# A change to a kernel

A Trainium2 kernel in raw Bass. Each change is traced through the code before it is run; then its result is given, and at the end why.

## The inputs

From the reference program:

~~~python
kernel_name = 'mk_hybrid_d1_jaxref_r8_d49a73'
~~~

The reference program's inputs, by name, type and shape:

~~~text
L0_attn_a_x: float32 [1, 1024, 256]
L0_attn_a_Wq: float32 [256, 256]
L0_attn_a_bq: float32 [256]
L0_attn_a_Bq: float32 [16, 256]
L0_attn_a_Aq: float32 [256, 16]
L0_attn_a_Wk: float32 [256, 256]
L0_attn_a_bk: float32 [256]
L0_attn_a_Bk: float32 [16, 256]
L0_attn_a_Ak: float32 [256, 16]
L0_attn_a_Wv: float32 [256, 256]
L0_attn_a_bv: float32 [256]
L0_attn_a_Bv: float32 [16, 256]
L0_attn_a_Av: float32 [256, 16]
L0_attn_a_Wo: float32 [256, 256]
L0_attn_a_bo: float32 [256]
L0_attn_a_Bo: float32 [16, 256]
L0_attn_a_Ao: float32 [256, 16]
L0_attn_b_Wqkv: float32 [256, 16, 48]
L0_attn_b_bqkv: float32 [16, 48]
L0_attn_b_Wout: float32 [16, 16, 256]
L0_attn_b_bout: float32 [256]
L0_ffn_w1: float32 [1024, 256]
L0_ffn_b1: float32 [1024]
L0_ffn_w2: float32 [256, 1024]
L0_ffn_b2: float32 [256]
~~~

## The kernel

This version passes the check below. Parts that the changes do not touch are left out, as marked.

~~~python
from contextlib import ExitStack
import concourse.bass as bass
from concourse import mybir
F32 = mybir.dt.float32
BF16 = mybir.dt.bfloat16
F16 = mybir.dt.float16
U32 = mybir.dt.uint32
ALU = mybir.AluOpType
ACT = mybir.ActivationFunctionType
AX_X = mybir.AxisListType.X
P = 128
T, D, H, HD, RANK, FF = 1024, 256, 16, 16, 16, 1024
TT = T // P
PAIRS = TT // 2
DC = D // P
FC = FF // P
HC = P // HD
G = 4
NG = H // G
HALF = T // 2
NU = NG * 2
# ... lines 22 to 25 left out
STEPS = TT * G
SHIFT_AT = 23
RING_USES = (STEPS + 1) // 3
FILLS = G * TT // 2
LEAD = 7
LORA_SCALE = 8.0 / RANK
SCALE = HD ** -0.5
EPS = 1e-5
NEG = -1e9
WQ_EPS = 1e-8
X_SCALE = 2048.0
K_, Q_, V_, O_ = range(4)
PAIR_BANKS = (0, 2)
# ... lines 39 to 45 stand in the diff
    yield ("at",)
    for m in range(4):
        yield ("wt", m)
        yield ("lnt", 0, m)
    for i in range(EARLY_ITEMS):
        yield ("proj", i)
def beside_max_pass():
# ... lines 53 to 143 stand in the diff
    for e in [*events, *tail_events()]:
        of[e] = count.get(e[0], 0)
        count[e[0]] = of[e] + 1
    return of
def ring_place(s, last):
    return s + (s >= SHIFT_AT and not last)
def ring_fills(place, i):
    return (place - i) // len(SCORE_BANKS) + 1
class Banks:
# ... lines 153 to 155 left out
    def claim(self, key, bank):
        self.of[key] = (bank, self.count[bank])
        self.count[bank] += 1
def plan_banks():
    banks = Banks()
    for n, key in enumerate([*setup_order(), *beside_max_pass()]):
        banks.claim(key, SETUP_BANKS[n % len(SETUP_BANKS)])
    base = list(banks.count)
    for b in PAIR_BANKS:
        banks.count[b] += NU * FILLS // 2
# ... lines 166 to 173 stand in the diff
    number = numbered()
    events = list(tail_events())
    norms = [e for e in number if e[0] == "norm"]
    kparts_dram = nc.dram_tensor("k_parts", [NPART, DC, P, T], BF16, kind="Internal").ap()
    qparts_dram = nc.dram_tensor("q_parts", [NPART, 2, DC, P, HALF], BF16, kind="Internal").ap()
    with ExitStack() as ctx:
        def sb(name, shape, dt=F32):
            return ctx.enter_context(nc.sbuf_tensor(name, shape, dt))
        def sem(name):
            return ctx.enter_context(nc.semaphore(name))
        x_res = sb("x_res", [P, TT, D])
        xn = sb("xn", [P, 2, 2, D])
        xT = sb("xT", [P, DC, T])
        w_nat = sb("w_nat", [P, 4, DC, D])
        wT = sb("wT", [P, 4, DC, D])
        a_all = sb("a_all", [P, DC, 4, 32])
        b_all = sb("b_all", [P, D])
        aT = sb("aT", [P, D])
# ... lines 192 to 195 left out
        o_un = parts[:, 0:8192].bitcast(F32).rearrange("p (g t) -> p g t", g=NG)
# ... lines 197 to 199 left out
        k_group = pack[:, 0:16384].rearrange("p (g j t) -> p g j t", g=NG, j=G)
        q_group = pack[:, 16384:32768].rearrange("p (s g j t) -> p s g j t", s=2, g=NG, j=G)
        g_parts = pack[:, 0:24576].rearrange("p (a f t) -> p a f t", a=NPART, f=FC)
        g_full = pack[:, 24576:28672].bitcast(F32).rearrange("p (r t) -> p r t", r=4)
        qkv_rooms = wT[:, 0:3, :, :].rearrange("p m c d -> p (m c d)")
        qkv = [room.rearrange("p (h n) -> p h n", h=H)
               for room in (qkv_rooms[:, 0:768], qkv_rooms[:, 768:1536],
                            cut[:, :, :].rearrange("p a t -> p (a t)")[:, 0:768])]
        v_sb = sb("v_sb", [P, TT, H, HD])
        x12 = v_sb[:, :, :, :].rearrange("p t h d -> p (t h d)").bitcast(F16).rearrange("p (n c t) -> p n c t", n=2, c=DC)
        v_slot = sb("v_slot", [P, 2, TT, G, 32])
        pbuf = sb("pbuf", [P, 2, G, HALF])
        pflat = pbuf[:, :, :, :].rearrange("p a g t -> p (a g t)")
        prod = pflat[:, 0:3072].rearrange("p (r n) -> p r n", r=3)
# ... lines 214 to 217 left out
        probs = late[:, 1024:1536].rearrange("p (r i j) -> p r i j", r=2, i=H)
        s_raw = sb("s_raw", [P, 2, H, H])
        w_out = sb("w_out", [P, DC, D])
        wqkv = w_nat[:, 0:3, :, :].rearrange("p m c d -> p (m c d)").rearrange("p (c n) -> p c n", c=DC)
        bqkv = sb("bqkv", [1, H * 3 * HD])
        w1_nat = sb("w1_nat", [P, FC, D])
        w2_nat = sb("w2_nat", [P, DC, FF])
        w1T = w1_nat[:, 0:4, :].rearrange("p f d -> p (f d)").bitcast(F16).rearrange("p (c f) -> p c f", c=DC)
        w2T = w2_nat[:, 0:1, :].rearrange("p c f -> p (c f)").bitcast(BF16).rearrange("p (f d) -> p f d", f=FC)
        tern1 = sb("tern1", [P, FC, D], BF16)
# ... lines 228 to 236 left out
        b1_col = sb("b1_col", [P, FC])
        rows = sb("rows", [P, 3, D])
        bv_row = sb("bv_row", [1, D])
        stats = sb("stats", [P, TT, 6])
        mv = sb("mv", [P, TT, 2])
        rstd = sb("rstd", [P, TT])
# ... lines 243 to 245 left out
        mx = sb("mx", [P, 2, G * TT // 2])
        mrest = sb("mrest", [P, G * TT // 2])
# ... lines 248 to 292 left out
        g_rest = sem("g_rest")
        g2_ready = sem("g2_ready")
        g3_ready = sem("g3_ready")
        products = sem("products")
        reduced = sem("reduced")
        shifted = sem("shifted")
        exped = sem("exped")
# ... lines 300 to 308 left out
        def is_filled(eng, key):
            b, n = uses[key]
            eng.wait_ge(filled[b], n + 1)
            return ps[:, b, :]
        def is_drained(eng, key):
            b, n = uses[key]
            eng.wait_ge(drained[b], n + 1)
        def fill_sem(key):
            return filled[uses[key][0]]
        def drain_sem(key):
            return drained[uses[key][0]]
        def factors(t, quad, out):
            nj, i = 4 * quad + 4, slice(4 * quad, 4 * quad + 4)
            shape = [P, 4, nj, HD]
            in0 = qkv[t % 3][:, i, 0:HD].unsqueeze(2).broadcast_to(shape)
            in1 = qkv[t % 3][:, 0:nj, HD:2 * HD].unsqueeze(1).broadcast_to(shape)
# ... lines 325 to 327 left out
        def _(sp):
# ... lines 329 to 335 left out
            for n, name in enumerate(("L0_attn_a_bo", "L0_ffn_b2", "L0_attn_b_bout")):
                sp.dma_start(rows[:, n, :], bass.AP(a[name].tensor, 0, [[0, P], [1, D]])).then_inc(rows_in, 16)
# ... lines 338 to 352 left out
            def pack_k(n, c, h0, nh, done):
                sp.wait_ge(parts_out[n], 16)
                at = kparts_dram[0:1, c:c + 1, :, :].offset + h0 * T
                for row, first, count in ((0, 0, 3), (3, 0, 3), (6, 0, 1)):
                    src = bass.AP(kparts_dram.tensor, at + first * DC * P * T,
# ... lines 358 to 360 left out
            def pack_q(n, c, s, h0, nh, done):
                sp.wait_ge(parts_out[n], 16)
                at = qparts_dram[0:1, s:s + 1, c:c + 1, :, :].offset + h0 * HALF
                for row, part, count in ((0, 0, 3), (3, 1, 3), (6, 2, 1)):
                    src = bass.AP(qparts_dram.tensor, at + part * 2 * DC * P * HALF,
# ... lines 366 to 369 left out
            pack_k(0, 0, 0, G, k_packed[0])
            store_q(1, 0, 0)
            pack_q(1, 0, 0, 0, G, q_packed[0])
            store_q(2, 0, 1)
            pack_q(2, 0, 1, 0, HC, q_packed[1])
            pack_k(0, 0, G, G, k_packed[1])
            pack_q(1, 0, 0, G, G, q_packed[2])
# ... lines 377 to 382 left out
            def land_shift(g, qh, u):
                if isinstance(u, int) and u == 0:
                    is_drained(sp, ("shift",))
                else:
                    i = SHIFT_AT % len(SCORE_BANKS)
                    b = SCORE_BANKS[i]
                    sp.wait_ge(drained[b], u * RING_USES + (base[b] + ring_fills(SHIFT_AT, i) - RING_USES))
                n = G * TT // 2
                for j in range(NPART):
                    sp.dma_start(q_rows[ROWS + j:ROWS + j + 1, qh, bass.ds(g * G, G), :]
# ... lines 393 to 395 left out
            with sp.Fori(0, NG - 1) as g:
                land_shift(g, 1, g * 2 + 1)
                land_shift(g + 1, 0, g * 2 + 2)
            land_shift(NG - 1, 1, NU - 1)
            ov = a["out"].rearrange("o (t p) d -> (o p) t d", p=P)
            for p in range(PAIRS):
                for t in (2 * p, 2 * p + 1):
                    is_drained(sp, ("y", 1, t))
# ... lines 404 to 406 left out
        def _(pool):
# ... lines 408 to 422 left out
            def inverse_deviations(k, p):
                pool.wait_ge(stats_ready, number["var", k, p] + 1)
                pool.tensor_tensor(rstd[:, 2 * p:2 * p + 2], rstd[:, 2 * p:2 * p + 2], minus_half[:, :], ALU.pow) \
                    .then_inc(rstd_ready, 1)
            def add_bias(r, p):
                pool.wait_ge(xn_ready, number["norm", r, p] + 1)
# ... lines 429 to 451 left out
                add_bias(0, p)
            is_drained(pool, ("wsum",))
            for n, (w, tern) in enumerate(((w1_nat, tern1), (w2_nat, tern2))):
                wf = w[:, :, :].rearrange("p c d -> p (c d)")
                tf = tern[:, :, :].rearrange("p c d -> p (c d)")
                for c in range(4):
                    v = slice(512 * c, 512 * c + 512)
                    link(pool.tensor_scalar(below[:, :], wf[:, v], thr[:, n, 1:2], None, ALU.is_lt))
                    link(pool.tensor_scalar(above[:, :], wf[:, v], thr[:, n, 0:1], None, ALU.is_gt))
# ... lines 461 to 473 stand in the diff
                pool.tensor_tensor(out, in0, in1, ALU.mult).then_inc(products, 1)
                made[0] += 1
            for e in events:
                if e[0] == "var":
# ... lines 478 to 488 stand in the diff
            for m, name in ((K_, "Wk"), (Q_, "Wq")):
                act.dma_start(w_nat[:, m, :, :],
                              a[f"L0_attn_a_{name}"].rearrange("(c p) d -> p c d", p=P)).then_inc(w_in[m], 16)
            act.wait_ge(ab_padded, 1)
            for m, n in ((K_, "k"), (Q_, "q"), (V_, "v"), (O_, "o")):
                act.dma_start(a_all[:, :, m, 0:RANK], a[f"L0_attn_a_A{n}"].rearrange("(c p) r -> p c r", p=P)) \
                    .then_inc(ab_in, 16)
                act.dma_start(b_all[32 * m:32 * m + RANK, :], a[f"L0_attn_a_B{n}"]).then_inc(ab_in, 16)
            for n, name in enumerate(("bk", "bq")):
# ... lines 498 to 504 left out
            is_filled(act, ("at",))
            act.mul(aT[:, :], bank(("at",))[:, 0:D], LORA_SCALE).then_inc(drain_sem(("at",)), 1)
            def evacuate_lnt(k, p):
                src = is_filled(act, ("lnt", k, p)).rearrange("p (c t) -> p c t", c=DC)
                act.copy(xT[:, :, 256 * p:256 * p + 256], src).then_inc(drain_sem(("lnt", k, p)), 1)
            for m in range(4):
                key = ("wt", m)
                src = is_filled(act, key)
                if m in (K_, Q_):
                    for c in range(DC):
                        ins = act.copy(wT[:, m, c, :].rearrange("p (f d h) -> p f d h", f=DC, d=HD),
                                       src[:, D * c:D * c + D].rearrange("p (f h d) -> p f d h", f=DC, h=HC))
                else:
                    ins = act.copy(wT[:, m, :, :], src.rearrange("p (c n) -> p c n", c=DC))
                ins.then_inc(drain_sem(key), 1)
# ... lines 520 to 524 left out
            act.mul(kq_bias[:, 1, :], kq_bias[:, 1, :], SCALE).then_inc(bias_scaled, 1)
            act.wait_ge(bias_scaled, 1)
            def project_out(i):
                m, c, s = ITEMS[i]
                key = ("proj", i)
                src = is_filled(act, key)
# ... lines 531 to 533 left out
                scale = 1.0 if m == K_ else SCALE
                bias = kq_bias[:, 0 if m == K_ else 1, c:c + 1]
                act.activation(cut[:, i % 2, :], src, ACT.Identity, bias=bias, scale=scale)
                act.activation(first, src, ACT.Identity, bias=bias, scale=scale).then_inc(drain_sem(key), 1)
            for i in range(EARLY_ITEMS):
                project_out(i)
            for key in beside_max_pass():
                if key[0] == "proj":
                    project_out(key[1])
                if key[0] == "v":
                    src = is_filled(act, key)
                    act.copy(v_sb[:, key[1], :, :], src[:, 0:D].rearrange("p (h d) -> p h d", h=H)).then_inc(drain_sem(key), 1)
# ... lines 546 to 553 left out
            def copy_shift(u):
                if isinstance(u, int) and u == 0:
                    key = ("shift",)
                    src = is_filled(act, key)[:, 0:P // 2].bitcast(BF16)
                    act.copy(m_rows[:, :], src).then_inc(drain_sem(key), 1)
                    return
                i = SHIFT_AT % len(SCORE_BANKS)
                b = SCORE_BANKS[i]
                act.wait_ge(filled[b], u * RING_USES + (base[b] + ring_fills(SHIFT_AT, i) - RING_USES))
                act.copy(m_rows[:, :], ps[:, b, 0:P // 2].bitcast(BF16)).then_inc(drained[b], 1)
            def evacuate_pv(g, qh, u):
                act.wait_ge(filled[PV_BANK], base[PV_BANK] + u + 1)
                act.copy(o_un[:, bass.ds(g, 1), HALF * qh:HALF * qh + HALF].rearrange("p g t -> p (g t)"),
                         ps[:, PV_BANK, :]).then_inc(drained[PV_BANK], 1)
            def exp_tile(u, s):
                c, j = divmod(s, G)
                place = ring_place(s, isinstance(u, int) and u == NU - 1)
                i = place % len(SCORE_BANKS)
                b = SCORE_BANKS[i]
                act.wait_ge(filled[b], base[b] + u * RING_USES + ring_fills(place, i))
                if j == 0 and not (isinstance(u, int) and u == 0 and c < 2):
                    if c == 1:
                        act.wait_ge(filled[PV_BANK], base[PV_BANK] + u)
# ... lines 577 to 590 stand in the diff
            for t in range(TT):
                is_drained(act, ("v", t))
            act.wait_ge(pads, 1)
            for qh in (0, 1):
                act.copy(v_slot[:, qh, :, :, 0:HD], v_sb[:, :, 0:G, :]).then_inc(v_slot_ready, 1)
            copy_shift(0)
            act.wait_ge(parts_out[4], 16)
            act.wait_ge(parts_out[5], 16)
            for s in range(G):
                exp_tile(0, s)
            with act.Fori(0, NG - 1) as g:
# ... lines 602 to 616 stand in the diff
                act.copy(oT[:, number[key] % 2, :, :], is_filled(act, key)[:, 0:D].rearrange("p (c t) -> p c t", c=DC)) \
                    .then_inc(drain_sem(key), 1)
            def first_x_part(k, p):
                src = is_filled(act, ("lnt", k, p)).rearrange("p (c t) -> p c t", c=DC)
                act.mul(x12[:, 0, :, 256 * p:256 * p + 256], src, X_SCALE).then_inc(x1_ready, 1)
            def gelu(key):
                _, r, s, f = key
                src = is_filled(act, key)
                n = number[key]
                if n >= 4:
                    act.wait_ge(g3_ready, n - 3)
                act.activation(g_full[:, n % 4, :], src, ACT.Gelu, bias=b1_col[:, f:f + 1])
# ... lines 629 to 660 stand in the diff
            def link(ins):
                steps[0] += 1
                ins.then_inc(dve_step, 1)
                dve.wait_ge(dve_step, steps[0])
            dve.memset(m_parts[:, :], 0.0)
            link(dve.memset(a_all[:, :, :, :].rearrange("p c m r -> p (c m r)"), 0.0))
            dve.memset(b_all[:, :], 0.0).then_inc(ab_padded, 1)
            def variances(k, p):
                if k == 0:
# ... lines 670 to 680 left out
            def normalise(k, p):
                n = number["norm", k, p]
                dve.wait_ge(rstd_ready, number["var", k, p] + 1)
                if n >= 2:
                    is_filled(dve, ("lnt", *norms[n - 2][1:]))
# ... lines 686 to 695 left out
            def middle_part(i):
# ... lines 697 to 700 left out
                is_drained(dve, ("proj", i))
# ... lines 702 to 705 left out
            n_max = G * TT // 2
# ... lines 707 to 731 left out
            src = is_filled(dve, ("wsum",))
            dve.tensor_scalar(thr[:, :, 0], src[:, 0:2], 0.5 / (FF * D), 0.5 * WQ_EPS, ALU.mult, ALU.max)
            dve.tensor_scalar(thr[:, :, 1], src[:, 0:2], -0.5 / (FF * D), -0.5 * WQ_EPS, ALU.mult, ALU.min) \
                .then_inc(drain_sem(("wsum",)), 1)
# ... lines 736 to 742 left out
            with dve.Fori(0, NG - 1) as g:
# ... lines 744 to 747 left out
            unit_max(NU - 2, 1)
            def residual(r, t, key):
                dve.wait_ge(bias_added, 2 * number["norm", r, t // 2] + t % 2 + 1)
                src = is_filled(dve, key)
                dve.tensor_tensor(x_res[:, t, :], src[:, 0:D], x_res[:, t, :], ALU.add).then_inc(drain_sem(key), 1)
                if t % 2 == 1 and r < 3:
                    is_drained(dve, key)
            def divide(key):
                t = key[1]
                src = is_filled(dve, key).rearrange("p (h n) -> p h n", h=H)
                link(dve.reciprocal(rsum[:, t % 2, :], src[:, :, HD]))
                n = number["o", "a", t]
                if n >= 2:
                    is_filled(dve, outs[n - 2])
                dve.tensor_tensor(o_norm[:, n % 2, :].rearrange("p (h n) -> p h n", h=H), src[:, :, 0:HD],
                                  rsum[:, t % 2, :].unsqueeze(2).broadcast_to([P, H, HD]), ALU.mult) \
                    .then_inc(drain_sem(key), 1)
            def second_x_part(k, p):
                key = ("lnt", k, p)
                is_filled(dve, key)
                dve.wait_ge(x1_ready, x12_pairs.index(key) + 1)
                v = slice(256 * p, 256 * p + 256)
                dve.scalar_tensor_tensor(out=x12[:, 1, :, v], in0=bank(key).rearrange("p (c t) -> p c t", c=DC),
                                         scalar=X_SCALE, in1=x12[:, 0, :, v], op0=ALU.mult, op1=ALU.subtract) \
# ... lines 772 to 781 stand in the diff
                    slot = prod[:, taken[0] % 3, :]
                    taken[0] += 1
                    dve.wait_ge(products, taken[0])
                    _, _, terms = factors(t, quad, slot)
                    dve.tensor_reduce(dst, terms, AX_X, ALU.add).then_inc(reduced, 1)
                    return
                in0, in1, terms = factors(t, quad, prod_own[quad])
                link(dve.tensor_tensor(terms, in0, in1, ALU.mult))
                ins = dve.tensor_reduce(dst, terms, AX_X, ALU.add)
                if quad == 0:
                    link(ins)
            def soften(t):
                dve.wait_ge(reduced, taken[0])
                p = probs[:, t % 2, :, :]
                link(dve.tensor_tensor(p, s_raw[:, t % 2, :, :], causal[:, :, :], ALU.add))
                link(dve.tensor_reduce(hmax[:, :], p, AX_X, ALU.max))
                dve.tensor_tensor(p, p, hmax[:, :].unsqueeze(2).broadcast_to([P, H, H]), ALU.subtract).then_inc(shifted, 1)
            def head_outputs(t):
                w = probs[:, t % 2, :, :]
                dve.wait_ge(exped, t + 1)
                dve.tensor_reduce(v_sum[:, :], qkv[t % 3][:, :, 2 * HD:3 * HD].rearrange("p j d -> p d j"), AX_X, ALU.add)
                link(dve.tensor_reduce(hsum[:, :], w, AX_X, ALU.add))
                link(dve.reciprocal(hsum[:, :], hsum[:, :]))
                link(dve.tensor_tensor(w, w, hsum[:, :].unsqueeze(2).broadcast_to([P, H, H]), ALU.mult))
                link(dve.tensor_reduce(w_sum[:, :], w, AX_X, ALU.add))
                n = number["o", "b", t]
                is_filled(dve, outs[n - 2])
                dve.tensor_tensor(o_norm[:, n % 2, :].rearrange("p (h n) -> p h n", h=H),
                                  w_sum[:, :].unsqueeze(2).broadcast_to([P, H, HD]),
                                  v_sum[:, :].unsqueeze(1).broadcast_to([P, H, HD]), ALU.mult).then_inc(divided, 1)
            outs = [e for e in events if e[0] == "o"]
            x12_pairs = [e for e in events if e[0] == "lnt" and e[1] != 2]
# ... lines 814 to 840 stand in the diff
            def lora_a_transposed(key):
                pe.wait_ge(consts, 2)
                pe.wait_ge(ab_in, 16 * 8)
                out = to_fill(pe, key)
                for c in range(DC):
                    ins = pe.transpose(out[:, P * c:P * c + P], a_all[:, c, :, :].rearrange("p m r -> p (m r)"), ident[:, :])
                ins.then_inc(fill_sem(key), 1)
            def merged_weight(key):
                m = key[1]
                if m == 0:
                    is_drained(pe, ("at",))
# ... lines 852 to 854 left out
                for c in range(DC):
                    pe.matmul(out[:, D * c:D * c + D], b_all[r, P * c:P * c + P], aT[r, :], start=True, stop=False)
                    for o in range(DC):
                        ins = pe.matmul(out[:, D * c + P * o:D * c + P * o + P], w_nat[:, m, o, P * c:P * c + P],
                                        ident[:, :], start=False, stop=(o == DC - 1))
                ins.then_inc(fill_sem(key), 1)
            def transpose_pair(key):
                _, k, p = key
                n = number["norm", k, p]
# ... lines 864 to 870 left out
            def project(key):
                m, c, s = ITEMS[key[1]]
                if key[1] == 0:
                    for i in range(4):
                        is_drained(pe, ("wt", i))
                for p in (2 * s, 2 * s + 1):
                    is_drained(pe, ("lnt", 0, p))
# ... lines 878 to 882 left out
            def project_v(key):
# ... lines 884 to 887 left out
                out = to_fill(pe, key)[:, 0:D]
# ... lines 889 to 896 left out
            setup = {"at": lora_a_transposed, "wt": merged_weight, "lnt": transpose_pair, "proj": project,
# ... lines 898 to 900 left out
            def max_tile(g, qh, u, k):
                j, qt = divmod(k, TT // 2)
                b = PAIR_BANKS[k % 2]
                at = bass.ds(g, 1)
# ... lines 905 to 908 left out
                for n in (0, 1):
                    ins = pe.matmul(ps[:, b + n, :], q_group[0:ROWS, qh, at, j, P * qt:P * qt + P].rearrange("p g t -> p (g t)"),
                                    k_group[0:ROWS, at, j, HALF * n:HALF * n + HALF].rearrange("p g t -> p (g t)"),
                                    start=True, stop=True)
                ins.then_inc(filled[b], 1)
            def shift_rows(u):
# ... lines 915 to 918 left out
                else:
                    i = SHIFT_AT % len(SCORE_BANKS)
                    b = SCORE_BANKS[i]
                    pe.wait_ge(drained[b], u * RING_USES + (base[b] + ring_fills(SHIFT_AT, i) - RING_USES - 1))
                pe.transpose(ps[:, b, 0:P // 2].bitcast(BF16), m_parts[:, :], identb[:, :]).then_inc(filled[b], 1)
            def score_tile(g, qh, u, s):
                c, j = divmod(s, G)
                place = ring_place(s, isinstance(u, int) and u == NU - 1)
                i = place % len(SCORE_BANKS)
                b = SCORE_BANKS[i]
                pe.wait_ge(drained[b], base[b] + u * RING_USES + (ring_fills(place, i) - 1))
                at = bass.ds(g, 1)
                pe.matmul(ps[:, b, :], k_group[0:SROWS, at, j, P * c:P * c + P].rearrange("p g t -> p (g t)"),
                          q_group[0:SROWS, qh, at, j, :].rearrange("p g t -> p (g t)"), start=True, stop=True) \
                    .then_inc(filled[b], 1)
            def times_v(qh, u, c):
                place = ring_place(G * c + G - 1, isinstance(u, int) and u == NU - 1)
                i = place % len(SCORE_BANKS)
                b = SCORE_BANKS[i]
                pe.wait_ge(drained[b], base[b] + u * RING_USES + ring_fills(place, i))
                if c == 0:
                    pe.wait_ge(v_slot_ready, u + 1)
                    pe.wait_ge(drained[PV_BANK], base[PV_BANK] + u)
                for j in range(G):
                    ins = pe.matmul(ps[32 * j:32 * j + 32, PV_BANK, :], v_slot[:, qh, c, j, :], pbuf[:, c % 2, j, :],
                                    start=(c == 0), stop=(c == TT - 1))
                ins.then_inc(pv_chunk if c < TT - 1 else filled[PV_BANK], 1)
# ... lines 946 to 964 left out
            def unit(g, qh, u, nxt, after):
                fill = LEAD
                for s in range(2, STEPS + 2):
                    if s == SHIFT_AT and nxt is not None:
                        shift_rows(nxt[2])
                    if s < STEPS:
                        score_tile(g, qh, u, s)
                    elif nxt is not None:
                        if s == STEPS:
                            pe.wait_ge(shift_landed, (u + 2) * 48)
                        score_tile(*nxt, s - STEPS)
                    if s % 2 == 1:
                        if fill < FILLS and nxt is not None:
                            max_tile(*nxt, fill)
                        elif fill >= FILLS and after is not None:
                            max_tile(*after, fill - FILLS)
                        fill += 1
                    if s % G == 1 and s > G:
                        times_v(qh, u, s // G - 1)
            pe.wait_ge(shift_landed, 48)
            score_tile(0, 0, 0, 0)
            score_tile(0, 0, 0, 1)
            with pe.Fori(0, NG - 1) as g:
# ... lines 988 to 1004 stand in the diff
                        ins = pe.transpose(out[:, D * f + P * c:D * f + P * c + P],
                                           tern2[:, c, P * (4 * n + f):P * (4 * n + f) + P], identb[:, :])
                ins.then_inc(fill_sem(key), 1)
            def o_to_tokens(key):
                t = key[1]
                if t % 4 == 0:
                    pe.wait_ge(drained[PV_BANK], base[PV_BANK] + NU - 1 + t // 4)
                out = to_fill(pe, key)
                for g in range(NG):
                    ins = pe.transpose(out[:, P * g:P * g + P], o_un[:, g, P * t:P * t + P], ident[:, :])
                ins.then_inc(fill_sem(key), 1)
            def o_to_features(key):
                _, which, t = key
                n = number[key]
                if which == "a":
                    is_drained(pe, ("ao_t", t))
# ... lines 1021 to 1026 left out
            def project_o(key):
                which, t = ("a" if key[0] == "ao_y" else "b"), key[1]
                is_drained(pe, ("o", which, t))
                if which == "b" and t == 0:
                    pe.wait_ge(wout_in, 16)
                w = wT[:, O_, :, :] if which == "a" else w_out
                out = to_fill(pe, key)[:, 0:D]
                for c in range(DC):
                    ins = pe.matmul(out, oT[:, number["o", which, t] % 2, c, :], w[:, c, :], start=(c == 0),
                                    stop=(c == DC - 1))
                ins.then_inc(fill_sem(key), 1)
            def hidden(key):
                _, r, h, f = key
                k = 1 if r == 0 else 3
# ... lines 1041 to 1047 stand in the diff
                        ins = pe.matmul(out, w1T[:, c, P * f:P * f + P], x12[:, n, c, HALF * h:HALF * h + HALF],
                                        start=(n == 0 and c == 0), stop=(n == 1 and c == DC - 1))
                ins.then_inc(fill_sem(key), 1)
# ... lines 1051 to 1058 stand in the diff
                        ins = pe.matmul(out, g_parts[:, n, f, P * t:P * t + P], w2T[:, f, :],
                                        start=(f == 0 and n == 0), stop=(f == FC - 1 and n == NPART - 1))
                ins.then_inc(fill_sem(key), 1)
            def heads_qkv(key):
                t = key[1]
                cols = slice(0, 512) if key[0] == "qk" else slice(512, 768)
                is_drained(pe, ("lnt", 2, t // 2))
                if t == 0:
                    pe.wait_ge(wqkv_in, 32)
                out = to_fill(pe, key)[:, 0:cols.stop - cols.start]
                pe.matmul(out, ones[0:1, :], bqkv[:, cols], start=True, stop=False)
# ... lines 1070 to 1080 stand in the diff
    import numpy as _np
    import concourse.bacc as _bacc
    from concourse import mybir as _mybir
    from concourse.bass_utils import run_bass_kernel_spmd as _run
    nc = _bacc.Bacc("TRN2", target_bir_lowering=False, num_devices=1)
    arrays, aps = {}, {}
    for name in _INS:
        v = _np.ascontiguousarray(inputs[name])
        arrays[f"in_{name}_dram"] = v
        aps[name] = nc.dram_tensor(f"in_{name}_dram", v.shape, _mybir.dt.from_np(v.dtype), kind="ExternalInput").ap()
    aps["out"] = nc.dram_tensor("out_dram", (1, T, D), F32, kind="ExternalOutput").ap()
# ... lines 1092 to 1094 left out
~~~

## The check

Each version is built for the chip and then run in the instruction-level simulator with its race detector on. The run must end, and the outputs must be finite and agree with the reference within bounds. A version can fail by a data race, a semaphore race, a deadlock, NaN or inf, wrong values, a read of memory that it has not written, or a refusal by the build. The simulator fills memory that was never written with NaN and refuses most reads of bytes that still belong to an earlier tile. The race detector takes semaphore waits and drains, with what follows from them, as order. Queue order serves between TensorE's matmuls and transposes, except in the row-tile case below; on another engine it does not order a compute instruction's write after an earlier compute instruction's read, whatever the distance. It also counts as data races, when nothing orders them, two engines on one PSUM bank and 32-partition quadrant, reads included; two matmuls from different row tiles of one tiling mode into one bank and quadrant; and two Pool instructions in which different Q7 cores both read or both write the same 16 partitions, the cores being counted from each operand's start partition. A wait on an engine's compute instruction covers its earlier compute instructions. Most reads of SBUF or PSUM bytes last written under another tensor's name are refused, padding included.

## Change 1, to the kernel above

~~~diff
--- before.py
+++ after.py
@@ -39,7 +39,8 @@
 SCORE_BANKS = (4, 5, 7)
 PV_BANK = 6
 SETUP_BANKS = (4, 5, 7, 6)
-TAIL_BANKS = (0, 2, 4, 5, 6, 7)
+BESIDE_LAST_UNIT = (0, 1, 2, 3)
+TAIL_BANKS = (4, 5, 7, 6, 0, 1, 2, 3)
 ITEMS = [(K_, 0, 0), (K_, 0, 1), (Q_, 0, 0), (Q_, 0, 1), (K_, 1, 0), (K_, 1, 1), (Q_, 1, 0), (Q_, 1, 1)]
 EARLY_ITEMS = 6
 def setup_order():
@@ -53,91 +54,74 @@
     return [("proj", i) for i in range(EARLY_ITEMS, len(ITEMS))] + [("v", t) for t in range(TT)] + [("wsum",), ("shift",)]
 QUADS = H // 4
 POOL_QUADS = (3, 2)
-def finish_tile(r, t):
-    k = r + 1
+LAST_STEP = 0.5
+OUT_AT, OUT_STEP = (4.5, 18.0), 1.7
+FFN_AT, H_STEP, Y_STEP = ((18.5, 42.0), (99.0, 131.0)), 1.7, 2.6
+HEADS_AT, HEADS_STEP = (52.0, 84.0), 8.0
+def pair_slots(k, p, at):
     if k < 4:
-        if t % 2 == 1:
-            yield ("var", k, t // 2)
-def last_norm(k, s):
-    yield ("norm", k, 2 * s + 1)
-    yield ("lnt", k, 2 * s)
-    yield ("lnt", k, 2 * s + 1)
-def attention_out(s):
-    t0 = 4 * s
-    for i in range(t0, t0 + 6):
-        if i < t0 + 4:
-            yield ("ao_t", i)
-        if t0 <= i - 1 < t0 + 4:
-            yield ("o", "a", i - 1)
-        if t0 <= i - 2:
-            yield ("ao_y", i - 2)
-            yield from finish_tile(0, i - 2)
-        if i == t0 + 4:
-            yield ("norm", 1, 2 * s)
-    yield from last_norm(1, s)
-def ffn(r, s):
-    k = 2 * r + 1
-    for f in range(FC + 2):
-        if f < FC:
-            yield ("h", r, s, f)
-        if 0 <= f - 1 < FC:
-            yield ("g", r, s, f - 1)
-        if 0 <= f - 2:
-            yield ("g2", r, s, f - 2)
-    for t in range(4 * s, 4 * s + 4):
-        yield ("y", r, t)
-        yield from finish_tile(k, t)
-        if k < 3 and t % 4 == 3:
-            yield ("norm", k + 1, 2 * s)
-    if k < 3:
-        yield from last_norm(k + 1, s)
-def head_attention(s):
-    t0 = 4 * s
-    yield ("qkv", t0)
-    for i in range(t0, t0 + 6):
-        if i < t0 + 3:
-            yield ("qkv", i + 1)
+        yield at, ("var", k, p)
+        yield at + 1.6, ("norm", k, p)
+        yield at + 2.4, ("lnt", k, p)
+        yield at + 2.8, ("lnt_out", k, p)
+        if k != 2:
+            yield at + 3.4, ("x_rest", k, p)
+def last_unit_slots():
+    for s in range(2, STEPS):
+        yield LAST_STEP * s, ("score", s)
+    for s in range(G, STEPS):
+        yield LAST_STEP * s + 0.3, ("exp", s)
+    for c in range(TT):
+        yield LAST_STEP * (G * c + 5) + 0.2, ("pv", c)
+    yield LAST_STEP * (STEPS + 1) + 1.2, ("pv_out",)
+def output_slots(s):
+    for i in range(4):
+        t, at = 4 * s + i, OUT_AT[s] + OUT_STEP * i
+        yield at, ("ao_t", t)
+        yield at + 0.5, ("div", t)
+        yield at + 1.6, ("o", "a", t)
+        yield at + 1.9, ("o_out", "a", t)
+        yield at + 2.5, ("ao_y", t)
+        yield at + 3.4, ("res", 0, t)
+        if t % 2:
+            yield from pair_slots(1, t // 2, at + 3.5)
+def ffn_slots(r, s):
+    for f in range(FC):
+        at = FFN_AT[r][s] + H_STEP * f
+        for n, kind in enumerate(("h", "gelu", "g_rest", "g2", "g3")):
+            yield at + (0.0, 0.9, 2.1, 2.8, 3.4)[n], (kind, r, s, f)
+    for i in range(4):
+        t, at = 4 * s + i, FFN_AT[r][s] + H_STEP * FC + 3.5 + Y_STEP * i
+        yield at, ("y", r, t)
+        yield at + 2.7, ("res", 2 * r + 1, t)
+        if t % 2:
+            yield from pair_slots(2 * r + 2, t // 2, at + 2.8)
+def heads_slots(s):
+    for i in range(4):
+        t, at = 4 * s + i, HEADS_AT[s] + HEADS_STEP * i
+        yield at, ("qk", t)
+        yield at + 2.6, ("kv", t)
+        yield at + 2.7, ("qk_out", t)
+        yield at + 4.0, ("kv_out", t)
         for n in range(QUADS):
-            if i < t0 + 4:
-                yield ("s", i, QUADS - 1 - n)
-        if i < t0 + 4:
-            yield ("soft", i)
-        if t0 <= i - 1 < t0 + 4:
-            yield ("div", i - 1)
-            yield ("o", "b", i - 1)
-        if t0 <= i - 2:
-            yield ("bo_y", i - 2)
-            yield from finish_tile(2, i - 2)
-        if i == t0 + 4:
-            yield ("norm", 3, 2 * s)
-    yield from last_norm(3, s)
-def merged(a, b):
-    a, b = list(a), list(b)
-    out, i, j = [], 0, 0
-    while i < len(a) or j < len(b):
-        if j >= len(b) or (i < len(a) and i * len(b) <= j * len(a)):
-            out.append(a[i])
-            i += 1
-        else:
-            out.append(b[j])
-            j += 1
-    return out
+            quad = QUADS - 1 - n
+            yield at + 4.6 + 2.0 * n, ("prod", t, quad)
+            yield at + 6.9 + (0.0, 2.0, 3.0, 4.3)[n], ("sum", t, quad)
+        yield at + 12.2, ("soft", t)
+        yield at + 13.5, ("exp_heads", t)
+        yield at + 14.0, ("wv", t)
+        yield at + 16.3, ("o", "b", t)
+        yield at + 16.7, ("o_out", "b", t)
+        yield at + 17.2, ("bo_y", t)
+        yield at + 18.2, ("res", 2, t)
+        if t % 2:
+            yield from pair_slots(3, t // 2, at + 18.3)
 def tail_events():
-    yield from (("w", n) for n in range(4))
-    yield from attention_out(0)
-    yield from merged(attention_out(1), ffn(0, 0))
-    yield from merged(ffn(0, 1), head_attention(0))
-    yield from merged(head_attention(1), ffn(1, 0))
-    yield from ffn(1, 1)
-def tail_order():
-    for e in tail_events():
-        if e[0] == "w":
-            yield ("w1t" if e[1] % 2 == 0 else "w2t", e[1] // 2)
-        elif e[0] == "qkv":
-            yield ("qk", e[1])
-            yield ("kv", e[1])
-        elif e[0] in ("ao_t", "o", "ao_y", "lnt", "h", "y", "bo_y"):
-            yield e
+    slots = [*last_unit_slots(), *((2.0 + n, ("w", n)) for n in range(4))]
+    for s in (0, 1):
+        slots += [*output_slots(s), *ffn_slots(0, s), *heads_slots(s), *ffn_slots(1, s)]
+    return [event for _, event in sorted(slots, key=lambda slot: slot[0])]
+TAIL_FILLS = ("w", "ao_t", "o", "ao_y", "lnt", "h", "y", "qk", "kv", "bo_y")
 def numbered():
     of, count = {}, {}
     events = [(kind, 0, p) for kind in ("var", "norm", "lnt") for p in range(PAIRS)]
@@ -166,8 +150,13 @@
     for i, b in enumerate(SCORE_BANKS):
         banks.count[b] += (NU - 1) * RING_USES + ring_fills(STEPS - 1, i)
     banks.count[PV_BANK] += NU
-    for n, key in enumerate(tail_order()):
-        banks.claim(key, TAIL_BANKS[n % len(TAIL_BANKS)])
+    ring, n = BESIDE_LAST_UNIT, 0
+    for e in tail_events():
+        if e == ("pv", TT - 1):
+            ring, n = TAIL_BANKS, 0
+        if e[0] in TAIL_FILLS:
+            banks.claim(e, ring[n % len(ring)])
+            n += 1
     return banks.of, base
 def build(nc, a):
     uses, base = plan_banks()
@@ -461,13 +450,15 @@
                     pool.tensor_tensor(tf[:, v], above[:, :], below[:, :], ALU.subtract).then_inc(tern_ready, 1)
                     pool.wait_ge(tern_ready, 4 * n + c + 1)
             def third_gelu_part(r, s, f):
-                n = number["g2", r, s, f]
+                n = number["h", r, s, f]
                 pool.wait_ge(g2_ready, n + 1)
                 v = slice(HALF * s, HALF * s + HALF)
                 pool.tensor_tensor(g_parts[:, 2, f, v], g_full[:, n % 4, :], g_parts[:, 1, f, v], ALU.subtract) \
                     .then_inc(g3_ready, 1)
             made = [0]
             def product(t, quad):
+                if quad == QUADS - 1:
+                    is_drained(pool, ("kv", t))
                 if made[0] >= 3:
                     pool.wait_ge(reduced, made[0] - 2)
                 in0, in1, out = factors(t, quad, prod[:, made[0] % 3, :])
@@ -478,11 +469,9 @@
                     inverse_deviations(*e[1:])
                 if e[0] == "norm":
                     add_bias(*e[1:])
-                if e[0] == "g2":
+                if e[0] == "g3":
                     third_gelu_part(*e[1:])
-                if e[0] == "s" and e[2] in POOL_QUADS:
-                    if e[2] == QUADS - 1:
-                        is_drained(pool, ("kv", e[1]))
+                if e[0] == "prod" and e[2] in POOL_QUADS:
                     product(e[1], e[2])
         @block.scalar
         def _(act):
@@ -577,14 +566,13 @@
                     else:
                         act.wait_ge(pv_chunk, u * (TT - 1) + (c - 1 if c else 0))
                 act.activation(pbuf[:, c % 2, j, :], ps[:, b, :], ACT.Exp).then_inc(drained[b], 1)
-            def exp_unit(g, qh, u, more=True, last=False):
+            def exp_unit(g, qh, u, more=True):
                 for s in range(G, STEPS):
-                    if s == SHIFT_AT and not last:
+                    if s == SHIFT_AT:
                         copy_shift(u + 1)
                     exp_tile(u, s)
-                if not last:
-                    for s in range(G):
-                        exp_tile(u + 1, s)
+                for s in range(G):
+                    exp_tile(u + 1, s)
                 evacuate_pv(g, qh, u)
                 if more:
                     act.copy(v_slot[:, qh, :, :, 0:HD], v_sb[:, :, bass.ds((g + 1) * G, G), :]).then_inc(v_slot_ready, 1)
@@ -602,15 +590,12 @@
                 exp_unit(g, 0, g * 2)
                 exp_unit(g, 1, g * 2 + 1)
             exp_unit(NG - 1, 0, NU - 2, more=False)
-            exp_unit(NG - 1, 1, NU - 1, more=False, last=True)
             def ternary_out(n):
-                c = n // 2
+                c, key = n // 2, ("w", n)
                 if n % 2 == 0:
-                    key = ("w1t", c)
                     act.activation(w1T[:, c, :], is_filled(act, key).bitcast(BF16), ACT.Identity,
                                    scale=1.0 / X_SCALE).then_inc(drain_sem(key), 1)
                 else:
-                    key = ("w2t", c)
                     act.copy(w2T[:, 4 * c:4 * c + 4, :].rearrange("p f d -> p (f d)"),
                              is_filled(act, key).bitcast(BF16)).then_inc(drain_sem(key), 1)
             def o_out(key):
@@ -629,32 +614,41 @@
                 act.activation(g_parts[:, 0, f, HALF * s:HALF * s + HALF], src, ACT.Gelu, bias=b1_col[:, f:f + 1]) \
                     .then_inc(drain_sem(key), 1)
             def gelu_second(r, s, f):
-                n = number["g2", r, s, f]
+                n = number["h", r, s, f]
                 act.wait_ge(g_rest, n + 1)
                 act.copy(g_parts[:, 1, f, HALF * s:HALF * s + HALF], g_full[:, n % 4, :]).then_inc(g2_ready, 1)
-            def qkv_out(t):
-                flat = qkv[t % 3].rearrange("p h n -> p (h n)")
+            def qk_out(t):
                 if t >= 3:
                     act.wait_ge(divided, t - 2)
-                act.copy(flat[:, 0:512], is_filled(act, ("qk", t))).then_inc(drain_sem(("qk", t)), 1)
-                act.copy(flat[:, 512:768], is_filled(act, ("kv", t))[:, 0:D]).then_inc(drain_sem(("kv", t)), 1)
+                act.copy(qkv[t % 3].rearrange("p h n -> p (h n)")[:, 0:512], is_filled(act, ("qk", t))) \
+                    .then_inc(drain_sem(("qk", t)), 1)
+            def kv_out(t):
+                act.copy(qkv[t % 3].rearrange("p h n -> p (h n)")[:, 512:768], is_filled(act, ("kv", t))[:, 0:D]) \
+                    .then_inc(drain_sem(("kv", t)), 1)
+            def exp_heads(t):
+                act.wait_ge(shifted, t + 1)
+                act.activation(probs[:, t % 2, :, :], probs[:, t % 2, :, :], ACT.Exp, scale=SCALE).then_inc(exped, 1)
             for e in events:
+                if e[0] == "exp":
+                    exp_tile(NU - 1, e[1])
+                if e[0] == "pv_out":
+                    evacuate_pv(NG - 1, 1, NU - 1)
                 if e[0] == "w":
                     ternary_out(e[1])
-                if e[0] == "o":
-                    o_out(e)
-                if e[0] == "lnt":
+                if e[0] == "o_out":
+                    o_out(("o", *e[1:]))
+                if e[0] == "lnt_out":
                     (evacuate_lnt if e[1] == 2 else first_x_part)(*e[1:])
-                if e[0] == "h":
-                    gelu(e)
+                if e[0] == "gelu":
+                    gelu(("h", *e[1:]))
                 if e[0] == "g2":
                     gelu_second(*e[1:])
-                if e[0] == "qkv":
-                    qkv_out(e[1])
-                if e[0] == "soft":
-                    t = e[1]
-                    act.wait_ge(shifted, t + 1)
-                    act.activation(probs[:, t % 2, :, :], probs[:, t % 2, :, :], ACT.Exp, scale=SCALE).then_inc(exped, 1)
+                if e[0] == "qk_out":
+                    qk_out(e[1])
+                if e[0] == "kv_out":
+                    kv_out(e[1])
+                if e[0] == "exp_heads":
+                    exp_heads(e[1])
         @block.vector
         def _(dve):
             steps = [0]
@@ -772,10 +766,12 @@
                     .then_inc(drain_sem(key), 1)
             def gelu_rest(r, s, f):
                 is_drained(dve, ("h", r, s, f))
-                g = g_full[:, number["g", r, s, f] % 4, :]
+                g = g_full[:, number["h", r, s, f] % 4, :]
                 dve.tensor_tensor(g, g, g_parts[:, 0, f, HALF * s:HALF * s + HALF], ALU.subtract).then_inc(g_rest, 1)
             taken = [0]
             def head_scores(t, quad):
+                if quad == QUADS - 1:
+                    is_drained(dve, ("kv", t))
                 nj, i = 4 * quad + 4, slice(4 * quad, 4 * quad + 4)
                 dst = s_raw[:, t % 2, i, 0:nj]
                 if quad in POOL_QUADS:
@@ -814,27 +810,24 @@
             dve.wait_ge(pads, 2)
             dve.wait_ge(consts, 6)
             for e in events:
-                if e[0] == "ao_t":
-                    divide(e)
-                if e[0] in ("ao_y", "bo_y"):
-                    residual(0 if e[0] == "ao_y" else 2, e[1], e)
-                if e[0] == "y":
-                    residual(2 * e[1] + 1, e[2], e)
+                if e[0] == "div":
+                    divide(("ao_t", e[1]))
+                if e[0] == "res":
+                    r, t = e[1:]
+                    residual(r, t, (("ao_y", t), ("y", 0, t), ("bo_y", t), ("y", 1, t))[r])
                 if e[0] == "var":
                     variances(*e[1:])
                 if e[0] == "norm":
                     normalise(*e[1:])
-                if e[0] == "lnt" and e[1] != 2:
+                if e[0] == "x_rest":
                     second_x_part(*e[1:])
-                if e[0] == "g":
+                if e[0] == "g_rest":
                     gelu_rest(*e[1:])
-                if e[0] == "s":
-                    if e[2] == QUADS - 1:
-                        is_drained(dve, ("kv", e[1]))
+                if e[0] == "sum":
                     head_scores(e[1], e[2])
                 if e[0] == "soft":
                     soften(e[1])
-                if e[0] == "div":
+                if e[0] == "wv":
                     head_outputs(e[1])
         @block.tensor
         def _(pe):
@@ -988,17 +981,17 @@
                 unit(g, 0, g * 2, (g, 1, g * 2 + 1), (g + 1, 0, g * 2 + 2))
                 unit(g, 1, g * 2 + 1, (g + 1, 0, g * 2 + 2), (g + 1, 1, g * 2 + 3))
             unit(NG - 1, 0, NU - 2, (NG - 1, 1, NU - 1), None)
-            unit(NG - 1, 1, NU - 1, None, None)
-            def w1_transposed(key):
-                c = key[1]
-                if c == 0:
+            def w_transposed(key):
+                n, second = divmod(key[1], 2)
+                if key[1] == 0:
                     pe.wait_ge(tern_ready, 8)
+                (w2_transposed if second else w1_transposed)(key, n)
+            def w1_transposed(key, c):
                 out = to_fill(pe, key).bitcast(BF16)
                 for f in range(FC):
                     ins = pe.transpose(out[:, P * f:P * f + P], tern1[:, f, P * c:P * c + P], identb[:, :])
                 ins.then_inc(fill_sem(key), 1)
-            def w2_transposed(key):
-                n = key[1]
+            def w2_transposed(key, n):
                 out = to_fill(pe, key).bitcast(BF16)
                 for f in range(4):
                     for c in range(DC):
@@ -1041,7 +1034,7 @@
                 if f == 0:
                     for p in (2 * h, 2 * h + 1):
                         is_drained(pe, ("lnt", k, p))
-                    is_drained(pe, ("w1t", 1))
+                    is_drained(pe, ("w", 2))
                 out = to_fill(pe, key)
                 for n in (0, 1):
                     for c in range(DC):
@@ -1051,8 +1044,8 @@
             def ffn_out(key):
                 _, r, t = key
                 if t % 4 == 0:
-                    pe.wait_ge(g3_ready, number["g2", r, t // 4, FC - 1] + 1)
-                    is_drained(pe, ("w2t", 1))
+                    pe.wait_ge(g3_ready, number["h", r, t // 4, FC - 1] + 1)
+                    is_drained(pe, ("w", 3))
                 out = to_fill(pe, key)[:, 0:D]
                 for f in range(FC):
                     for n in range(NPART):
@@ -1070,11 +1063,16 @@
                 for d in range(DC):
                     ins = pe.matmul(out, xT[:, d, P * t:P * t + P], wqkv[:, d, cols], start=False, stop=(d == DC - 1))
                 ins.then_inc(fill_sem(key), 1)
-            tail = {"w1t": w1_transposed, "w2t": w2_transposed, "ao_t": o_to_tokens, "o": o_to_features,
-                    "ao_y": project_o, "lnt": transpose_pair, "h": hidden, "y": ffn_out, "qk": heads_qkv,
-                    "kv": heads_qkv, "bo_y": project_o}
-            for key in tail_order():
-                tail[key[0]](key)
+            tail = {"w": w_transposed, "ao_t": o_to_tokens, "o": o_to_features, "ao_y": project_o,
+                    "lnt": transpose_pair, "h": hidden, "y": ffn_out, "qk": heads_qkv, "kv": heads_qkv,
+                    "bo_y": project_o}
+            for e in events:
+                if e[0] == "score":
+                    score_tile(NG - 1, 1, NU - 1, e[1])
+                if e[0] == "pv":
+                    times_v(1, NU - 1, e[1])
+                if e[0] in TAIL_FILLS:
+                    tail[e[0]](e)
 _INS = ["L0_attn_a_x", *[f"L0_attn_a_{w}{m}" for m in "qkvo" for w in "WbBA"], "L0_attn_b_Wqkv", "L0_attn_b_bqkv",
         "L0_attn_b_Wout", "L0_attn_b_bout", "L0_ffn_w1", "L0_ffn_b1", "L0_ffn_w2", "L0_ffn_b2"]
 def kernel(**inputs):
~~~

### Trace

1. Hunks, in order.
 - Constants: `BESIDE_LAST_UNIT = (0, 1, 2, 3)`, and `TAIL_BANKS` becomes eight banks, so 1 and 3 become tail banks.
 - `tail_events` becomes a list sorted by slot time. The last unit's score, exp and pv become events in it.
 - `plan_banks`: one ring before `("pv", 7)`, the other after it.
 - Pool: g3 numbered by "h"; the kv wait moves into `product`.
 - ACT: the last `exp_unit` is removed; qkv evacuation splits in two.
 - DVE: drains get their own events (`div`, `res`, `x_rest`).
 - PE: the last `unit` is removed; the keys "w1t"/"w2t" become "w".

2. Last unit on PE. Old `unit`: scores s=2..31, and `times_v` c=s//4-1 at s=5,9,...,33. New: score s at 0.5s and pv c at 0.5(4c+5)+0.2 = 2c+2.7. pv 0 falls after score 5 (2.5) and before score 6 (3.0); pv 7 is at 16.7, after score 31 (15.5). The order is the same. Scores 0 and 1 come from `unit(NG-1, 0, NU-2, ...)` through `nxt`.

3. Last unit on ACT. exp s is at 0.5s+0.3 from s=4; s=0..3 come from the unconditional `exp_tile(u + 1, s)` in unit NU-2. Score s needs exp s-3, at 0.5s-1.2: earlier. pv c needs exp 4c+3 at 2c+1.8: earlier. exp 4c needs pv c-2 at 2c-1.3: earlier. `u == NU - 1` is still an int, so `ring_place` drops the shift. Ring fills are 11, 11, 10, summing to 32 tiles. `copy_shift(u + 1)` runs in every remaining `exp_unit`, whose u ends at 6. The counts agree.

4. Do banks 1 and 3 start without protection? `max_tile` writes `ps[:, b + n, :]` but signals `filled[b]`, and `plan_banks` adds only to banks 0 and 2, so a first claim of bank 1 has count 0 and its own wait passes at once. The first fills are w0 (2.0) in bank 0, w1 (3.0) in bank 1, w2 (4.0) in bank 2, ao_t 0 (4.5) in bank 3. w0's fill waits for bank 0's whole pair count and w2's for bank 2's. PE issues later work only after those waits, so bank 1 follows bank 0's drain and bank 3 follows bank 2's. The DVE line that signals the pair's drain, and the allocation of the semaphores, are left out.

5. Ring of four, first part: w3 (5.0) b0, o0 (6.1) b1, ao_t1 (6.2) b2, ao_y0 (7.0) b3, o1 (7.8) b0, ao_t2 (7.9) b1, ao_y1 (8.7) b2, o2 (9.5) b3, ao_t3 (9.6) b0, ao_y2 (10.4) b1, o3 (11.2) b2.
 The previous users drain earlier: w0 at 2.0, w1 at 3.0, w2 at 4.0, ao_t0 by `div` at 5.0, w3 at 5.0, o0 by `o_out` at 6.4, ao_t1 at 6.7, ao_y0 by `res` at 7.9, o1 at 8.1, ao_t2 at 8.4, ao_y1 at 9.6.
 ao_y3 and lnt(1,0) meet near 12.1 on b3/b0, whose users drained at 9.8 and 10.1. lnt(1,1) at 15.5 takes b1, drained at 11.3. No fill depends on a later event.

6. ao_t4 (18.0) takes bank 4, free after exp 30 at 15.3. Bank 6 is the fourth; `evacuate_pv` is at 17.7. Banks 0..3 are last drained by x_rest(1,1) at 16.5. The longest later drain is 2.7 (y to `res`, qk to `qk_out`); the densest stretch, y beside heads or h beside heads, puts well under eight fills in that span.

7. Does early output read `o_un` too soon? For t<4 `pe.wait_ge(drained[PV_BANK], base[PV_BANK] + NU - 1 + t // 4)` asks for units 0..6, which contains every qh=0 unit. t=4 asks for NU, met by the event at 17.7. The last evacuation writes columns 512..1023 while tokens 0..511 are read: disjoint.

8. `x12` lies on `v_sb`, and ACT now writes it at 12.5 inside the last unit. The last `v_sb` reads are ACT's own copies into `v_slot`, and ACT queue order does not order a write after a read. The writer waits `is_filled(act, ("lnt", 1, 0))`; PE fills that at 12.1, after pv 0 (2.7) passed `pe.wait_ge(v_slot_ready, u + 1)` with u+1=8. All eight copies precede it, so the write is ordered.

9. `g_parts` and `g_full` lie on `k_group`/`q_group`, read by scores until 15.5. The first gelu waits for h(0,0,0), issued by PE at 18.5; matmuls start and complete in program order by the Trainium skill's TensorE page. DVE and Pool follow by `is_drained(h)` and `g2_ready`. `prod` on `pbuf` starts at 56.6 behind a kv drain, itself behind PE. The definitions around `late` are left out; only `probs` of it is printed, written first at 64.2.

10. Data dependences between stages: ffn(0,0) at 18.5 needs x_rest 13.1 and 16.5. ffn(0,1) at 42 needs 26.6 and 30.0. heads at 52 need lnt_out 43.8 and 49.0; at 84, up to 72.5. ffn(1,0) at 99 needs 97.7; ffn(1,1) at 131 needs 129.7. y at 35.6 needs the last g3 at 33.8. `is_drained(pe, ("w", 2))` and `("w", 3)` are the last w1 and w2 halves, and a wait on ACT's instruction covers w0 and w1.

11. Numbering. h, gelu, g_rest, g2 and g3 keep one order, since the ffn ranges do not overlap; number["h"] serves all. gelu n=4 waits `g3_ready` 1, g3(0) at 21.9 before gelu at 26.2. lnt_out, x_rest and `x12_pairs` share one order. "o" a runs 0..7 before "o" b, so n-2 in `head_outputs` is 6 for t=0.

12. Heads pipeline. prod quad 3 at +4.6 and quad 2 at +6.6 match sum at +6.9 and +8.9; `made` and `taken` advance alike. soft at +12.2 waits `reduced` 2(t+1), before the next tile's sum at +14.9. wv(t) at +14.0 now follows soft(t) directly; exp_heads is at +13.5. `w_sum` and `v_sum` are rewritten by wv(t+1) only after soft(t+1)'s `link` waits, which cover the earlier read. `qk_out(t)` waits `divided` t-2, from wv(t-3). kv_out follows qk_out on ACT, so the kv drain covers both, for Pool in `product` and DVE in `head_scores`.

13. `oT[n % 2]` is rewritten by `o_out` n after PE's "o" n; PE issues `project_o` n-2 before that (t+2: 5.0 against 2.5). Closed by PE order plus `is_filled`. The variance at +3.5 follows `res` at +3.4, whose `is_drained(dve, key)` covers both tokens.

14. Weighing. Every wait traced refers to an event earlier in the shared order, which excludes a cycle, and no traced alias lacks a wait. The riskiest new access is ACT's write of `x12` over `v_sb` during the last unit, closed by `pe.wait_ge(v_slot_ready, u + 1)` ahead of the lnt fill; next is bank 1, closed by bank 0's wait. What remains is the unseen `late` views. The forecast is a pass.

Verdict before the run: it passes the check (chance of passing: 82 in 100).

### Result

The version passed the check.

## Why change 1 passed

A near version deadlocked:

~~~text
DeadlockException: Deadlock detected!
simulate(): machine quiescent with 10 timeline(s) still parked — deadlock:
  Core 0: PE waits for ACT, ACT waits for PE.
  The program has branches, so an instruction said to be still to come may never run.
  Core 0: PE is stuck at I-4211 (EventSemaphore, just before kernel.py:1041): drained1 (Sem109) is 12 and must be >= 14. ACT I-1201 (Activation, kernel.py:614) would add 1, but comes 14 instructions after I-1185, where ACT is stuck; 5 more instructions would add to it.
[cut]
~~~

From that version to this one:

~~~diff
--- before.py
+++ after.py
@@ -57,6 +57,6 @@
 LAST_STEP = 0.5
 OUT_AT, OUT_STEP = (4.5, 18.0), 1.7
-FFN_AT, H_STEP, Y_STEP = ((18.5, 42.0), (88.0, 122.0)), 1.7, 2.6
-HEADS_AT, HEADS_STEP = (52.0, 86.0), 8.0
+FFN_AT, H_STEP, Y_STEP = ((18.5, 42.0), (99.0, 131.0)), 1.7, 2.6
+HEADS_AT, HEADS_STEP = (52.0, 84.0), 8.0
 def pair_slots(k, p, at):
     if k < 4:
~~~

PE runs `for e in events` in the order of the slot times, and `hidden` at f == 0 does `is_drained(pe, ("lnt", k, p))` on both pairs of its half. PE itself issues those `lnt` fills, so each must sort before the `h` that waits for its drain. `FFN_AT` and `HEADS_AT` decide this.

Here pair (3, 1) belongs to t = 3, at 52 + 24 = 76: its `lnt` is at 96.7 and its `x_rest` at 97.7, before `h` at 99. Pair (3, 3) belongs to t = 7, at 84 + 24 = 108: 128.7 and 129.7, before 131.

The near version puts `h` at 88, ahead of the `lnt` at 96.7, so PE waits for a drain of a fill that stands later on its own queue. Its second half has the same fault: 122 against 130.7. The message shows PE stuck just before the matmul of `hidden` with `drained1` at 12 of 14, and ACT waiting for PE. The instruction said to be still to come is a gelu activation, so later `h` fills are stranded too. The message does not name the key, but a recount of the near version's slots does: the `lnt` of pair (3, 1) is the fourteenth fill of bank 1, and the thirteenth is an `h` at 91.4, which the gelu drains. The rule comes from the code.

On a chip. No chip run of this version is shown, and a pass in the simulator leaves that open.

The trace in hindsight. The forecast was right. Step 10 decided it: `ffn(1,0) at 99 needs 97.7; ffn(1,1) at 131 needs 129.7` recounts exactly and is the margin the near version lacks. Step 12 is false in "wv(t) at +14.0 now follows soft(t) directly": for t = 0, soft is at 64.2 and wv at 66.0, while `("res", 1, 5)` at 59.1 + 2.6 + 2.7 = 64.4 stands between them on DVE; the ordering argument there does not need it. Step 6 is false on the densest stretch: it is `h` beside the second output half, where eight fills run from 19.6 (`o` of t = 4) to 22.2 (`ao_y` of t = 5); the drains there take at most 1.0, so its conclusion stands. Step 14 ranked `x12` over `v_sb` as riskiest, though the 1.3 of slack in step 10 is where the near version broke. Step 4 rested on the left-out drain line and step 9 on the unseen `late` views; the pass settles both for the simulator only.

To carry over. When a change orders every engine's work by one list of hand-set slot times, compute for each stage the latest producer slot and its drain, and compare it with the consumer's first slot. A consumer sorted before a fill on its own queue waits for ever.
